# A change to a kernel

A Trainium2 kernel in raw Bass. Each change is traced through the code before it is run; then its result is given, and at the end why.

## The inputs

From the reference program:

~~~python
kernel_name = 'mk_seq_postln_d1_jaxref_r8_1f3d50'
~~~

The reference program's inputs, by name, type and shape:

~~~text
L0_attn_x: float32 [1, 2048, 128]
L0_attn_Wq: float32 [128, 1024]
L0_attn_Wk: float32 [128, 1024]
L0_attn_Wv: float32 [128, 256]
L0_attn_Wa: float32 [128, 8]
L0_attn_Wb: float32 [128, 8]
L0_attn_Wg: float32 [128, 256]
L0_attn_Wo: float32 [256, 128]
L0_attn_A_log: float32 [8]
L0_attn_dt_bias: float32 [8]
L0_attn_conv_q: float32 [1024, 4]
L0_attn_conv_k: float32 [1024, 4]
L0_attn_conv_v: float32 [256, 4]
L0_attn_o_norm_w: float32 [32]
L0_ffn_k0: bool [256, 512]
L0_ffn_k1: bool [512, 512]
L0_ffn_k2: bool [512, 128]
L0_ffn_s0: float32 []
L0_ffn_s1: float32 []
L0_ffn_s2: float32 []
~~~

## The kernel

This version passes the check below. Parts that the changes do not touch are left out, as marked.

~~~python
from contextlib import ExitStack
import concourse.bass as bass
from concourse import mybir
F32 = mybir.dt.float32
F16 = mybir.dt.float16
U8 = mybir.dt.uint8
ALU = mybir.AluOpType
ACT = mybir.ActivationFunctionType
AX = mybir.AxisListType
P = 128
C = 64
B = 32
GT = 512
TPG = GT // P
CPG = GT // C
# ... lines 16 to 18 left out
EARLY = 36
LN_EXP = "natural_log_exp_and_others"
LN2 = 0.6931471805599453
def weave(a, b):
    at = sorted([((k + 0.5) / len(a), 0, k) for k in range(len(a))] + [((k + 0.5) / len(b), 1, k) for k in range(len(b))])
    return [(a, b)[which][k] for _, which, k in at]
def order(groups, heads):
    def project(s):
        if s >= groups:
            return []
        out = []
        for i in range(2 * heads):
            out += [("begin", s, i), ("proj", s, i)]
            if i >= 2:
                out.append(("norm2", s, i - 2))
# ... lines 34 to 77 stand in the diff
                  k0, k1, k2, s0, s1, s2, out):
    T, D = x.shape
    H = A_log.shape[0]
    VD = Wv.shape[1] // H
    HV = H * VD
    F = k1.shape[0]
    assert D == P and Wq.shape[1] == H * P and HV == 2 * P and F == 4 * P and T % GT == 0
    NT = T // P
    NG = T // GT
    NP = 2 * H + 2
    HH = H // 2
    steps = order(NG, H)
# ... lines 90 to 99 stand in the diff
            return ctx.enter_context(nc.sbuf_tensor(name, shape, dt))
        def sem(name):
            return ctx.enter_context(nc.semaphore(name))
        bank = [ctx.enter_context(nc.psum_tensor(f"bank{i}", [P, 512], F32)) for i in range(8)]
        proj_bank, ring_bank, norm_bank = bank[0:2], (bank[2], bank[3], bank[6]), bank[7]
        read_ps = bank[4][:, 0:HV]
        state_ps = bank[4][:, HV:2 * HV]
# ... lines 107 to 115 left out
        wg = sb("wg", [P, HV])
        wab = sb("wab", [P, 2 * H])
        wo = sb("wo", [P, 2, P])
# ... lines 119 to 121 left out
        s_in = sb("s_in", [P, 3])
        s_work = sb("s_work", [P, 6])
        w0 = sb("w0", [P, F], F16)
        w1 = sb("w1", [P, 4, F], F16)
        w2 = sb("w2", [P, 4, P], F16)
# ... lines 127 to 131 left out
        kq = [sb(f"kq{i}", [P, H, TPG, 4 * C]) for i in range(2)]
# ... lines 133 to 143 left out
        unit = sb("unit", [P, B, B])
# ... lines 145 to 149 left out
        gate = [sb(f"gate{i}", [P, TPG, HV]) for i in range(2)]
        keyd = sb("keyd", [P, 2, H, P])
        state = sb("state", [P, 2, HV])
# ... lines 153 to 156 left out
        sol = sb("sol", [P, HV])
        o_t = sb("o_t", [P, TPG, HV])
# ... lines 159 to 183 left out
        k0_raw = k_raw[:, 0:2 * F].rearrange("p (a f) -> p a f", a=2)
        k1_raw = k_raw[:, 2 * F:6 * F].rearrange("p (a f) -> p a f", a=4)
        k2_raw = k_raw[:, 6 * F:6 * F + 4 * P].rearrange("p (a f) -> p a f", a=4)
# ... lines 187 to 189 left out
        w0_raw = amat[:, 3, :, :].rearrange("p h t -> p (h t)").bitcast(F16).rearrange("p (a f) -> p a f", a=2)
        scratch = nc.dram_tensor("scratch", (2, 2, P, B * B), F32, kind="Internal").ap()
        ld_x = [sem(f"ld_x{q}") for q in range(4)]
        ld_taps = [sem(f"ld_taps{q}") for q in range(5)]
        ld_w, ld_small, ld_mlp = sem("ld_w"), sem("ld_small"), sem("ld_mlp")
        consts = sem("consts")
        pool_done = sem("pool_done")
        dve_done = sem("dve_done")
        act_done = sem("act_done")
        xt_ps, xt_done = sem("xt_ps"), sem("xt_done")
# ... lines 200 to 206 stand in the diff
        rows_done = sem("rows_done")
        n2_max, log_done, norms_done, cneg_done = sem("n2_max"), sem("log_done"), sem("norms_done"), sem("cneg_done")
        gate_act, gate_done = sem("gate_act"), sem("gate_done")
# ... lines 210 to 216 stand in the diff
        keyd_done = sem("keyd_done")
        read_done, gp_step, rhs_done = sem("read_done"), sem("gp_step"), sem("rhs_done")
        solve_done, sol_done, state_mm, state_done, stateg_done = (sem("solve_done"), sem("sol_done"),
                                                                   sem("state_mm"), sem("state_done"),
                                                                   sem("stateg_done"))
        outs_done, o_done = sem("outs_done"), sem("o_done")
        rms_step, rms_ln, rms_done, o_ready = sem("rms_step"), sem("rms_ln"), sem("rms_done"), sem("o_ready")
        ot_done, ln_step, ln_ln, rstd_done, xn_done = (sem("ot_done"), sem("ln_step"),
                                                                sem("ln_ln"), sem("rstd_done"), sem("xn_done"))
        xh_done, xlo_done, h_hi, h_lo = sem("xh_done"), sem("xlo_done"), sem("h_hi"), sem("h_lo")
        y_step, y_ln, y_rstd, fin_done = sem("y_step"), sem("y_ln"), sem("y_rstd"), sem("fin_done")
        xres_in = [sem(f"xres_in{i}") for i in range(2)]
        stored = [sem(f"stored{i}") for i in range(2)]
        NCONST = 12
        N_SMALL, N_W, N_MLP = 9, 3, 3
# ... lines 232 to 241 left out
        def wait_ring(eng, step):
            eng.wait_ge(ring_done, ring_use[step] + 1)
            return ring_bank[ring_use[step] % 3]
        def bank_read(step):
            name, s, i = step
            tile = TPG * s + i
            return {"logs": (n2_max, s + 1), "gate": (gate_act, TPG // 2 * s + i + 1),
# ... lines 249 to 255 stand in the diff
        def _(sp):
            for q in range(4):
                sp.dma_start(x_in[:, 4 * q:4 * q + 4, :],
                             x[4 * q * P:(4 * q + 4) * P, :].rearrange("(n p) d -> p n d", p=P)).then_inc(ld_x[q], 16)
            sp.dma_start(wab[:, 0:H], Wa).then_inc(ld_small, 16)
            sp.dma_start(wab[:, H:2 * H], Wb).then_inc(ld_small, 16)
# ... lines 262 to 267 stand in the diff
            n = HH * P * TAPS
            for half in range(2):
                for w, conv in enumerate((conv_k, conv_q)):
                    sp.dma_start(taps_qk[:, w, half * n:(half + 1) * n],
# ... lines 272 to 284 stand in the diff
                    u = (4 * j + b) * H
                    sp.dma_start(scratch[0, s % 2, u:u + H, :].rearrange("h (i t) -> i h t", t=B),
                                 nmat[b * B:(b + 1) * B, j, :, b % 2 * B:(b % 2 + 1) * B]).then_inc(unit_out, 16)
            for name, s, i in steps:
                if name == "scores" and i % 2:
                    to_units(s, i // 2)
# ... lines 291 to 326 stand in the diff
            def then_next(ins):
                n_done[0] += 1
                ins.then_inc(pool_done, 1)
                pool.wait_ge(pool_done, n_done[0])
# ... lines 331 to 354 left out
            for a in range(2):
                half = slice(C * a, C * a + C)
                for w in range(2):
                    last = nc.gpsimd.tensor_copy(tri_kq[half, a, w, :], tri[half, :])
                if a == 0:
                    then_next(last)
            last.then_inc(consts, 1)
# ... lines 362 to 378 stand in the diff
                m, w = i // 2, i % 2
                pool.wait_ge(silu_done, NP * s + i + 1)
                if i >= 2:
                    pool.wait_ge(n2_done, 2 * H * s + i - 1)
                elif s > 0:
                    pool.wait_ge(ring_done, ring_use[("vals", s - 1, 1)] + 1)
# ... lines 385 to 388 left out
                nc.gpsimd.tensor_tensor(dst, src, src, ALU.mult).then_inc(sq_done, 1)
            def gates(s, jj):
                pool.wait_ge(gate_act, TPG // 2 * s + jj + 1)
                both = gate[s % 2][:, 2 * jj:2 * jj + 2, :].rearrange("p a (h v) -> p (a h) v", v=VD)
                nc.gpsimd.tensor_tensor(both, both, onw[:, :].unsqueeze(1).to_broadcast([P, 2 * H, VD]), ALU.mult
                                        ).then_inc(gate_done, 1)
            def decay(s, j):
                tile = TPG * s + j
                if tile >= 1:
                    pool.wait_ge(darg_done, tile)
                nc.gpsimd.tensor_tensor(g_tri[:, :, :], over(tile_heads(g, tile), C),
                                        tri[:, :].unsqueeze(1).to_broadcast([P, H, C]), ALU.mult
                                        ).then_inc(gtri_done, 1)
                pool.wait_ge(cneg_done, s + 1)
                if tile >= 2:
                    pool.wait_ge(scores_done, 2 * (tile - 1))
                    pool.wait_ge(dend_done, tile - 1)
                nc.gpsimd.tensor_tensor(dec[:, tile % 2], over(tile_heads(cneg, j), C),
                                        later[:, :].unsqueeze(1).to_broadcast([P, H, C]), ALU.add
                                        ).then_inc(dmask_done, 1)
            def stateg(c):
                if c > 0:
                    pool.wait_ge(state_done, c)
                nc.gpsimd.tensor_tensor(heads(state_g[:, :]), heads(state[:, c % 2, :]),
                                        over(tile_heads(decay_end[:, c % 2], c // 2), VD), ALU.mult
                                        ).then_inc(stateg_done, 1)
# ... lines 415 to 426 stand in the diff
        def _(act):
            nc.scalar.preload_act_table_set(LN_EXP)
# ... lines 429 to 431 left out
            act.wait_ge(ld_small, 16 * N_SMALL + 16)
            nc.scalar.activation(neg_a[:, :], neg_a[:, :], ACT.Exp).then_inc(ea_done, 1)
# ... lines 434 to 437 left out
            def cum():
# ... lines 439 to 441 left out
                nc.scalar.activation(decay_end[:, :, :], bank[6][:, 0:2 * P].rearrange("p (a n) -> p a n", a=2),
                                     ACT.Exp).then_inc(dg_done, 1)
            def proj(s, i):
# ... lines 445 to 452 left out
                if s >= 2:
                    act.wait_ge(read_done, CPG * (s - 1))
# ... lines 455 to 469 left out
            def logs(s):
# ... lines 471 to 482 left out
            def decay(s, j):
# ... lines 484 to 490 left out
            def cross1(s, j):
                tile = TPG * s + j
                ps = wait_ring(act, ("cross1", s, j))
                if tile >= 1:
                    act.wait_ge(ring_done, ring_use[("cross2", (tile - 1) // TPG, (tile - 1) % TPG)] + 1)
                for a in range(2):
                    rows = slice(C * a + B, C * a + C)
                    last = nc.scalar.activation(z21[rows], ps[rows, 0:HV].rearrange("p (h t) -> p h t", t=B), ACT.Copy)
                last.then_inc(z21_done, 1)
            def cross2(s, j):
                ps = wait_ring(act, ("cross2", s, j))
                for a in range(2):
                    rows = slice(C * a, C * a + B)
                    last = nc.scalar.activation(umat[rows, j, :, B:C],
                                                ps[rows, 0:HV].rearrange("p (h t) -> p h t", t=B), ACT.Copy,
                                                scale=-1.0)
                last.then_inc(u12_done, 1)
            def solve(s, i):
                c = CPG * s + i
                rows = slice(C * (c % 2), C * (c % 2) + C)
                act.wait_ge(solve_done, c + 1)
# ... lines 512 to 518 stand in the diff
                nc.scalar.activation(orms[:, :], oss[:, :], ACT.Ln, scale=1.0 / VD, bias=eps[:, 0:1]
# ... lines 520 to 540 stand in the diff
            def up(s, j):
                tile = TPG * s + j
                ps = wait_ring(act, ("up", s, j))
                if tile >= 1:
                    act.wait_ge(ring_done, ring_use[("mid", (tile - 1) // TPG, (tile - 1) % TPG)] + 1)
                nc.scalar.activation(h1[:, 0, :], ps[:, :], ACT.Relu).then_inc(h_hi, 1)
            def mid(s, j):
                tile = TPG * s + j
                ps = wait_ring(act, ("mid", s, j))
# ... lines 550 to 556 stand in the diff
                nc.scalar.activation(rstd[:, :], mv[:, 1:2], ACT.Ln, bias=eps[:, 0:1]).then_inc(y_ln, 1)
# ... lines 558 to 564 stand in the diff
                elif name == "cum":
                    cum()
                elif name in do:
                    do[name](s, i)
        @block.vector
        def _(dve):
            n_done = [0]
            def then_next(ins):
                n_done[0] += 1
                ins.then_inc(dve_done, 1)
                dve.wait_ge(dve_done, n_done[0])
            vec = nc.vector
            dve.wait_ge(ld_small, 16 * N_SMALL + 16)
# ... lines 578 to 585 left out
            vec.tensor_scalar(s_work[:, 5:6], s_work[:, 4:5], s_in[:, 2:3], None, ALU.mult).then_inc(sgn_done, 1)
# ... lines 587 to 594 left out
            for i in range(NP):
                m, w = i // 2, i % 2
                src = wqk_raw[:, w, m * P:(m + 1) * P] if m < H else wv_raw[:, w * P:(w + 1) * P]
                dve.wait_ge(ld_taps[2 * (m // HH) + w if m < H else 4], 16)
# ... lines 599 to 620 left out
            def logs(s):
# ... lines 622 to 636 left out
            def vals(s, jj):
# ... lines 638 to 645 left out
            def decay(s, j):
                tile = TPG * s + j
                ps = wait_ring(dve, ("decay", s, j))
                dve.wait_ge(dmask_done, tile + 1)
                vec.tensor_tensor(dec[:, tile % 2], ps[:, :].rearrange("p (h t) -> p h t", t=C),
                                             dec[:, tile % 2], ALU.add).then_inc(darg_done, 1)
            def scores(s, i):
                j, hh = i // 2, i % 2
                tile = TPG * s + j
                hs = slice(HH * hh, HH * hh + HH)
                ps = wait_ring(dve, ("scores", s, i))[:, :].rearrange("p (h w t) -> p h w t", w=2, t=C)
                dve.wait_ge(dec_done, tile + 1)
                if s >= 1:
                    dve.wait_ge(unit_out, 16 * 4 * TPG * s)
                    dve.wait_ge(ring_done, ring_use[("cross1", s - 1, TPG - 1)] + 1)
                    dve.wait_ge(outs_done, CPG * s)
                vec.tensor_tensor(nmat[:, j, hs, :], ps[:, :, 0, :], dec[:, tile % 2, hs, :], ALU.mult)
                vec.tensor_tensor(amat[:, j, hs, :], ps[:, :, 1, :], dec[:, tile % 2, hs, :],
                                             ALU.mult).then_inc(scores_done, 1)
            def invert(s, t):
                base = 63 * s
                if t == 1:
                    dve.wait_ge(unit_in, 16 * (s + 1))
                    vec.memset(unit[:, :, :].rearrange("p i t -> p (i t)")[:, 0:B * B:B + 1], 1.0).then_inc(inv_step, 1)
                dve.wait_ge(inv_step, base + 2 * t - 1)
                cut = prod[:, 0:t * t].rearrange("p (r i) -> p r i", i=t)
                vec.tensor_tensor(cut, unit[:, 0:t, 0:t], unit[:, 0:t, t].unsqueeze(1).to_broadcast([P, t, t]),
                                  ALU.mult).then_inc(inv_step, 1)
                dve.wait_ge(inv_step, base + 2 * t)
# ... lines 675 to 681 stand in the diff
                    rows = slice(C * a, C * a + B)
                    last = vec.transpose(t11[rows], umat[rows, j, :, 0:B])
                last.then_inc(t11_done, 1)
            def keys(s, i):
                j, hh = i // 2, i % 2
                tile = TPG * s + j
                ps = wait_ring(dve, ("keys", s, i))
                dve.wait_ge(dend_done, tile + 1)
                if tile >= 2:
                    dve.wait_ge(state_mm, 2 * (tile - 1))
# ... lines 692 to 695 left out
            def read(s, i):
                c = CPG * s + i
                a, tile = c % 2, c // 2
                rows = slice(C * a, C * a + C)
                dve.wait_ge(read_done, c + 1)
                k_rows = slice(C * (1 - a), C * (2 - a))
                vec.tensor_tensor(heads(gpk[rows, :]), heads(read_ps[k_rows, :]),
                                  over(tile_heads(decay_kq[k_rows, a], tile), VD), ALU.mult).then_inc(gp_step, 1)
                vec.tensor_tensor(heads(gpq[rows, :]), heads(read_ps[rows, :]),
                                  over(tile_heads(decay_kq[rows, a], tile), VD), ALU.mult).then_inc(gp_step, 1)
                dve.wait_ge(gp_step, 2 * c + 1)
                dve.wait_ge(nv_done, TPG // 2 * (s + 1))
                if c >= 2:
                    dve.wait_ge(solve_done, c - 1)
                vec.tensor_tensor(rhs[rows, :], nv[rows, tile % TPG, :], gpk[rows, :], ALU.subtract
                                  ).then_inc(rhs_done, 1)
            def new_state(s, i):
                c = CPG * s + i
                dve.wait_ge(state_mm, c + 1)
                dve.wait_ge(stateg_done, c + 1)
                vec.tensor_tensor(state[:, (c + 1) % 2, :], state_ps, state_g[:, :], ALU.add).then_inc(state_done, 1)
            def outs(s, i):
                c = CPG * s + i
                tile = c // 2
                rows = slice(C * (c % 2), C * (c % 2) + C)
                dve.wait_ge(outs_done, c + 1)
# ... lines 722 to 728 stand in the diff
                tile = TPG * s + j
                o = o_t[:, tile % TPG, :]
                dve.wait_ge(o_done, 2 * tile + 2)
                dve.wait_ge(norms_done, s + 1)
                vec.tensor_tensor(heads(o), heads(o), over(tile_heads(inv_q[s % 2], j), VD), ALU.mult
                                  ).then_inc(rms_step, 1)
                dve.wait_ge(rms_step, 3 * tile + 1)
                vec.tensor_tensor(osq[:, :], o, o, ALU.mult).then_inc(rms_step, 1)
                dve.wait_ge(rms_step, 3 * tile + 2)
# ... lines 738 to 743 stand in the diff
                vec.tensor_tensor(heads(o), heads(o), over(orms[:, :], VD), ALU.mult).then_inc(o_ready, 1)
            def layer_stats(src, step_sem, base):
                vec.bn_stats(stats[:, :], src).then_inc(step_sem, 1)
                dve.wait_ge(step_sem, base + 2)
# ... lines 748 to 766 stand in the diff
            def hidden(name, s, j, buf):
                ps = wait_ring(dve, (name, s, j))
                dve.wait_ge(h_hi, 2 * (TPG * s + j) + (2 if name == "mid" else 1))
                vec.scalar_tensor_tensor(out=buf[:, 1, :], in0=ps[:, :], scalar=0.0, in1=buf[:, 0, :],
                                                    op0=ALU.max, op1=ALU.subtract).then_inc(h_lo, 1)
            def down(s, j):
                tile = TPG * s + j
                ps = wait_ring(dve, ("down", s, j))
                vec.scalar_tensor_tensor(out=x3[:, :], in0=ps[:, 0:P], scalar=s_work[:, 5:6],
                                                    in1=xn[:, tile % 2, :], op0=ALU.mult, op1=ALU.add
# ... lines 777 to 782 stand in the diff
                    dve.wait_ge(stored[tile % 2], 16 * (tile // 2))
# ... lines 784 to 790 stand in the diff
                    logs(s)
                elif name == "cum":
                    cum()
                elif name in ("up", "mid"):
                    hidden(name, s, i, h1 if name == "up" else h2)
                elif name in do:
                    do[name](s, i)
        @block.tensor
        def _(pe):
            mm = nc.tensor.matmul
# ... lines 801 to 806 left out
            pe.wait_ge(ld_small, 16 * N_SMALL + 16)
# ... lines 808 to 813 left out
            def cum():
                pe.wait_ge(consts, 2)
                pe.wait_ge(g_done, 1)
# ... lines 817 to 823 left out
            def take_ring(step):
                n = ring_use[step]
                if n >= 3:
                    pe.wait_ge(*bank_read(ring_steps[n - 3]))
                elif n == 2:
                    pe.wait_ge(dg_done, 1)
                return ring_bank[n % 3]
# ... lines 831 to 851 left out
            def logs(s, _):
# ... lines 853 to 864 left out
            def vals(s, jj):
# ... lines 866 to 872 left out
            def decay(s, j):
# ... lines 874 to 877 left out
            def scores(s, i):
                j, hh = i // 2, i % 2
# ... lines 880 to 888 left out
                last.then_inc(ring_done, 1)
            def cross1(s, j):
# ... lines 891 to 897 left out
                last.then_inc(ring_done, 1)
            def cross2(s, j):
                ps = take_ring(("cross2", s, j))
                pe.wait_ge(z21_done, TPG * s + j + 1)
                for a in range(2):
                    src, dst = slice(C * a + B, C * a + C), slice(C * a, C * a + B)
                    for h in range(H):
                        last = mm(ps[dst, h * B:(h + 1) * B], z21[src, h, :], umat[src, j, h, B:C],
                                  start=True, stop=True)
                last.then_inc(ring_done, 1)
            def keys(s, i):
                j, hh = i // 2, i % 2
                ps = take_ring(("keys", s, i))
                for h in range(HH):
# ... lines 912 to 925 stand in the diff
                pe.wait_ge(rhs_done, c + 1)
                pe.wait_ge(u12_done, c // 2 + 1)
                if c >= 1:
                    pe.wait_ge(o_done, c)
                for h in range(H):
# ... lines 931 to 946 stand in the diff
                for h in range(H):
# ... lines 948 to 973 stand in the diff
                        last = mm(ps[:, cols], w0[:, cols], xh[:, part, :], start=(part == 0), stop=(part == 1))
                last.then_inc(ring_done, 1)
            def mid(s, j):
                ps = take_ring(("mid", s, j))
                pe.wait_ge(h_lo, 2 * (TPG * s + j) + 1)
                for f in range(4):
                    cols = slice(f * P, (f + 1) * P)
# ... lines 981 to 984 left out
                last.then_inc(ring_done, 1)
            def down(s, j):
                ps = take_ring(("down", s, j))
                pe.wait_ge(h_lo, 2 * (TPG * s + j) + 2)
                for k in range(4):
                    for part in range(2):
                        last = mm(ps[:, 0:P], h2[:, part, k * P:(k + 1) * P], w2[:, k, :],
# ... lines 992 to 999 stand in the diff
                elif name in do:
                    do[name](s, i)
_NAMES = ("L0_attn_x L0_attn_Wq L0_attn_Wk L0_attn_Wv L0_attn_Wa L0_attn_Wb L0_attn_Wg L0_attn_Wo L0_attn_A_log "
          "L0_attn_dt_bias L0_attn_conv_q L0_attn_conv_k L0_attn_conv_v L0_attn_o_norm_w L0_ffn_k0 L0_ffn_k1 "
          "L0_ffn_k2 L0_ffn_s0 L0_ffn_s1 L0_ffn_s2").split()
def kernel(**inputs):
# ... lines 1006 to 1010 left out
    for name in _NAMES:
# ... lines 1012 to 1017 left out
        args.append(nc.dram_tensor(f"in_{name}", a.shape, mybir.dt.from_np(a.dtype), kind="ExternalInput").ap())
    T, D = arrays["in_L0_attn_x"].shape
    args.append(nc.dram_tensor("out", (T, D), F32, kind="ExternalOutput").ap())
# ... lines 1021 to 1023 left out
~~~

## The check

Each version is built for the chip and then run in the instruction-level simulator with its race detector on. The run must end, and the outputs must be finite and agree with the reference within bounds. A version can fail by a data race, a semaphore race, a deadlock, NaN or inf, wrong values, a read of memory that it has not written, or a refusal by the build. The simulator fills memory that was never written with NaN and refuses most reads of bytes that still belong to an earlier tile.

## Change 1, to the kernel above

~~~diff
--- before.py
+++ after.py
@@ -34,44 +34,41 @@
         out += [("norm2", s, i) for i in (2 * heads - 2, 2 * heads - 1)]
         out += [(name, s, i) for i in (2 * heads, 2 * heads + 1) for name in ("begin", "proj")]
         return out + [("gate", s, jj) for jj in range(TPG // 2)]
-    def solve_for(s):
-        first = [("logs", s, 0)] + [("vals", s, jj) for jj in range(TPG // 2)]
-        for j in range(TPG):
-            first.append(("decay", s, j))
-            for hh in range(2):
-                first.append(("scores", s, 2 * j + hh))
-        first.append(("units", s, 0))
-        second = [("invert", s, t) for t in range(1, B)] + [("blocks", s, 0)]
-        third = []
-        for j in range(TPG):
-            third += [("turn", s, j), ("cross1", s, j), ("cross2", s, j)]
-        return first, second, third
-    def recur(s, cs):
-        out = []
-        for c in cs:
-            if c % 2 == 0:
-                out += [("keys", s, c), ("keys", s, c + 1)]
-            out += [("read", s, c), ("solve", s, c), ("state", s, c), ("outs", s, c)]
-        return out
-    def finish(s, j):
-        return [(name, s, j) for name in ("rms", "mix", "ln1", "up", "mid", "down")]
     def prepare(s):
         if s >= groups:
             return []
-        first, second, third = solve_for(s)
-        ahead = project(s + 1)[:EARLY]
+        first = [("logs", s, 0)] + [("vals", s, jj) for jj in range(TPG // 2)]
+        blocks = []
+        for j in range(TPG):
+            blocks.append(("decay", s, j))
+            for hh in range(2):
+                blocks.append(("scores", s, 2 * j + hh))
+        blocks.append(("units", s, 0))
         if s > 0:
-            first = first[:3] + weave(first[3:], finish(s - 1, TPG - 1))
-        return first + (weave(second, ahead) if ahead else second) + third
+            blocks = weave(blocks, finish(s - 1, TPG - 1))
+        invert = [("invert", s, t) for t in range(1, B)] + [("blocks", s, 0)]
+        return first + blocks + weave(invert, project(s + 1)[:EARLY])
+    def recur(s, j):
+        c = 2 * j
+        out = [("keys", s, c), ("keys", s, c + 1), ("read_half", s, c), ("read", s, c)]
+        if j == 0:
+            out += [("turn", s, 0), ("cross1", s, 0), ("cross2", s, 0)]
+        out += [("solve", s, c), ("state_half", s, c), ("state", s, c), ("outs", s, c)]
+        if j + 1 < TPG:
+            out += [("turn", s, j + 1), ("cross1", s, j + 1)]
+        out += [("read_half", s, c + 1), ("read", s, c + 1)]
+        if j + 1 < TPG:
+            out.append(("cross2", s, j + 1))
+        return out + [("solve", s, c + 1), ("state_half", s, c + 1), ("state", s, c + 1), ("outs", s, c + 1)]
+    def finish(s, j):
+        return [(name, s, j) for name in ("rms", "gated", "turn_o", "mix", "ln1", "split", "up", "mid", "down", "ln2")]
     steps = project(0) + [("cum", 0, 0)] + prepare(0)
     for s in range(groups):
         ahead = project(s + 1)[EARLY:]
         n = -(-len(ahead) // TPG)
         for j in range(TPG):
-            part = ahead[j * n:(j + 1) * n] + (finish(s, j - 1) if j else [])
-            if j and len(ahead):
-                part = weave(ahead[j * n:(j + 1) * n], finish(s, j - 1))
-            steps += weave(recur(s, (2 * j, 2 * j + 1)), part) if part else recur(s, (2 * j, 2 * j + 1))
+            part = weave(ahead[j * n:(j + 1) * n], finish(s, j - 1) if j else [])
+            steps += weave(recur(s, j), part)
         steps += prepare(s + 1)
     return steps + finish(groups - 1, TPG - 1)
 def post_ln_block(nc, x, Wq, Wk, Wv, Wa, Wb, Wg, Wo, A_log, dt_bias, conv_q, conv_k, conv_v, o_norm_w,
@@ -90,10 +87,8 @@
     ring_use = {}
     for st in steps:
         name, s, i = st
-        if name in ("logs", "gate", "vals", "decay", "scores", "cross1", "cross2", "keys", "mix", "ln1", "up", "mid", "down"):
+        if name in ("logs", "gate", "vals", "decay", "scores", "cross1", "cross2", "keys", "turn_o", "mix", "split", "up", "mid", "down"):
             ring_use[st] = len(ring_use)
-            if name == "mix":
-                ring_use[("mix2", s, i)] = len(ring_use)
     ring_steps = list(ring_use)
     with ExitStack() as ctx:
         def sb(name, shape, dt=F32):
@@ -200,7 +195,7 @@
         z_ps, cum_ps = sem("z_ps"), sem("cum_ps")
         mag_done, lnp_done, g_done, lnb_done, dg_done = (sem("mag_done"), sem("lnp_done"), sem("g_done"),
                                                          sem("lnb_done"), sem("dg_done"))
-        ea_done, mlpw_done, sgn_done = sem("ea_done"), sem("mlpw_done"), sem("sgn_done")
+        ea_done, mlpw_step, mlpw_done, sgn_done = sem("ea_done"), sem("mlpw_step"), sem("mlpw_done"), sem("sgn_done")
         proj_done, wtap_done = sem("proj_done"), sem("wtap_done")
         silu_done, sq_done, n2_done = sem("silu_done"), sem("sq_done"), sem("n2_done")
         ring_done = sem("ring_done")
@@ -210,7 +205,9 @@
         gtri_done, dmask_done, darg_done, dec_done, dend_done = (sem("gtri_done"), sem("dmask_done"),
                                                                  sem("darg_done"), sem("dec_done"), sem("dend_done"))
         scores_done = sem("scores_done")
-        unit_out, unit_in, block_out, block_in = sem("unit_out"), sem("unit_in"), sem("block_out"), sem("block_in")
+        unit_out, unit_in = sem("unit_out"), sem("unit_in")
+        block_out = [sem(f"block_out{j}") for j in range(TPG)]
+        block_in = [sem(f"block_in{j}") for j in range(TPG)]
         inv_step = sem("inv_step")
         t11_done, z21_done, u12_done, nv_done = sem("t11_done"), sem("z21_done"), sem("u12_done"), sem("nv_done")
         zero_done = sem("zero_done")
@@ -249,7 +246,7 @@
                     "vals": (nv_done, TPG // 2 * s + i + 1), "decay": (darg_done, tile + 1),
                     "scores": (scores_done, 2 * TPG * s + i + 1), "keys": (keyd_done, 2 * TPG * s + i + 1),
                     "cross1": (z21_done, tile + 1), "cross2": (u12_done, tile + 1),
-                    "mix": (ot_done, tile + 1), "mix2": (ln_step, 3 * tile + 1), "ln1": (xlo_done, tile + 1),
+                    "turn_o": (ot_done, tile + 1), "mix": (ln_step, 3 * tile + 1), "split": (xlo_done, tile + 1),
                     "up": (h_lo, 2 * tile + 1), "mid": (h_lo, 2 * tile + 2), "down": (y_step, 3 * tile + 1)}[name]
         block = ctx.enter_context(nc.Block())
         @block.sync
@@ -262,6 +259,10 @@
             sp.dma_start(bias_ab[:, 0:H], dt_bias.partition_broadcast(P)).then_inc(ld_small, 16)
             sp.dma_start(neg_a[:, :], A_log.partition_broadcast(P)).then_inc(ld_small, 16)
             sp.dma_start(onw[:, :], o_norm_w.partition_broadcast(P)).then_inc(ld_small, 16)
+            sp.dma_start(wg[:, :], Wg).then_inc(ld_small, 16)
+            sp.dma_start(wo[:, :, :], Wo.rearrange("(a p) n -> p a n", p=P)).then_inc(ld_small, 16)
+            for n, s_n in enumerate((s0, s1, s2)):
+                sp.dma_start(s_in[:, n:n + 1], s_n.partition_broadcast(P)).then_inc(ld_small, 16)
             sp.dma_start(wqk_raw[:, 0, :], Wk).then_inc(ld_w, 16)
             sp.dma_start(wqk_raw[:, 1, :], Wq).then_inc(ld_w, 16)
             sp.dma_start(wv_raw, Wv).then_inc(ld_w, 16)
@@ -272,13 +273,9 @@
                                  conv.rearrange("c j -> (c j)")[half * n:(half + 1) * n].partition_broadcast(P)
                                  ).then_inc(ld_taps[2 * half + w], 16)
             sp.dma_start(taps_v, conv_v.rearrange("c j -> (c j)").partition_broadcast(P)).then_inc(ld_taps[4], 16)
-            sp.dma_start(wg[:, :], Wg).then_inc(ld_small, 16)
-            for n, s_n in enumerate((s0, s1, s2)):
-                sp.dma_start(s_in[:, n:n + 1], s_n.partition_broadcast(P)).then_inc(ld_small, 16)
             sp.dma_start(k0_raw, k0.rearrange("(a p) f -> p a f", p=P)).then_inc(ld_mlp, 16)
             sp.dma_start(k1_raw, k1.rearrange("(a p) f -> p a f", p=P)).then_inc(ld_mlp, 16)
             sp.dma_start(k2_raw, k2.rearrange("(a p) f -> p a f", p=P)).then_inc(ld_mlp, 16)
-            sp.dma_start(wo[:, :, :], Wo.rearrange("(a p) n -> p a n", p=P)).then_inc(ld_small, 16)
             def to_units(s, j):
                 sp.wait_ge(scores_done, 2 * (TPG * s + j) + 2)
                 for b in range(4):
@@ -291,36 +288,41 @@
                 elif name == "units":
                     sp.wait_ge(unit_out, 16 * 4 * TPG * (s + 1))
                     if s == 0:
-                        sp.wait_ge(mlpw_done, 1)
+                        sp.wait_ge(mlpw_done, 2)
                     else:
-                        sp.wait_ge(block_out, 16 * s)
+                        for j in range(TPG):
+                            sp.wait_ge(block_out[j], 16 * s)
                     sp.dma_start(unit[:, :, :].rearrange("p i t -> p (i t)"), scratch[0, s % 2]).then_inc(unit_in, 16)
                 elif name == "blocks":
                     sp.wait_ge(inv_step, 63 * (s + 1))
-                    sp.dma_start(scratch[1, s % 2], unit[:, :, :].rearrange("p i t -> p (i t)")).then_inc(block_out, 16)
-                    sp.wait_ge(block_out, 16 * (s + 1))
+                    for j in range(TPG):
+                        us = slice(4 * H * j, 4 * H * (j + 1))
+                        sp.dma_start(scratch[1, s % 2, us], unit[us, :, :].rearrange("p i t -> p (i t)")
+                                     ).then_inc(block_out[j], 16)
                     if s >= 1:
                         sp.wait_ge(solve_done, CPG * s)
                     sp.wait_ge(zero_done, 1)
                     for j in range(TPG):
+                        sp.wait_ge(block_out[j], 16 * (s + 1))
                         for b in range(4):
                             u = (4 * j + b) * H
                             sp.dma_start(umat[b * B:(b + 1) * B, j, :, b % 2 * B:(b % 2 + 1) * B],
                                          scratch[1, s % 2, u:u + H, :].rearrange("h (i t) -> i h t", t=B)
-                                         ).then_inc(block_in, 16)
+                                         ).then_inc(block_in[j], 16)
                 elif name == "rms":
                     tile = TPG * s + i
                     if tile >= 2:
                         sp.wait_ge(ln_step, 3 * (tile - 2) + 1)
                     sp.dma_start(xres[:, tile % 2, :], x[tile * P:(tile + 1) * P, :]).then_inc(xres_in[tile % 2], 16)
-                elif name == "down":
+                elif name == "ln2":
                     tile = TPG * s + i
                     sp.wait_ge(fin_done, tile + 1)
                     sp.dma_start(out[tile * P:(tile + 1) * P, :], fin[:, tile % 2, :]).then_inc(stored[tile % 2], 16)
             for i in range(2):
                 sp.wait_ge(stored[i], 16 * NT // 2)
             sp.wait_ge(unit_out, 16 * 4 * TPG * NG)
-            sp.wait_ge(block_out, 16 * NG)
+            for j in range(TPG):
+                sp.wait_ge(block_out[j], 16 * NG)
         @block.gpsimd
         def _(pool):
             n_done = [0]
@@ -362,17 +364,28 @@
             pool.wait_ge(consts, 2)
             pool.wait_ge(wtap_done, NP)
             nc.gpsimd.memset(umat[:, :, :, :], 0.0).then_inc(zero_done, 1)
-            def mlp_weights():
-                pool.wait_ge(ld_mlp, 16 * N_MLP)
-                pool.wait_ge(sgn_done, 1)
-                pool.wait_ge(dg_done, 1)
-                then_next(nc.gpsimd.tensor_scalar(w0_raw, k0_raw, 2.0, None, ALU.mult))
-                then_next(nc.gpsimd.tensor_tensor(w0[:, :], w0_raw[:, 0, :], w0_raw[:, 1, :], ALU.subtract))
-                nc.gpsimd.tensor_scalar(w2[:, :, :], k2_raw, 2.0, -1.0, ALU.mult, ALU.add)
-                then_next(nc.gpsimd.tensor_scalar(w1[:, :, :], k1_raw, 2.0, -1.0, ALU.mult, ALU.add))
-                nc.gpsimd.tensor_scalar(w0[:, :], w0[:, :], s_work[:, 1:2], None, ALU.mult)
-                nc.gpsimd.tensor_scalar(w1[:, :, :], w1[:, :, :], s_work[:, 3:4], None, ALU.mult
-                                        ).then_inc(mlpw_done, 1)
+            def mlp_weights(part):
+                if part == 0:
+                    pool.wait_ge(ld_mlp, 16 * N_MLP)
+                    pool.wait_ge(sgn_done, 1)
+                    nc.gpsimd.tensor_scalar(w0_raw, k0_raw, 2.0, None, ALU.mult).then_inc(mlpw_step, 1)
+                elif part == 1:
+                    pool.wait_ge(mlpw_step, 1)
+                    nc.gpsimd.tensor_tensor(w0[:, :], w0_raw[:, 0, :], w0_raw[:, 1, :], ALU.subtract
+                                            ).then_inc(mlpw_step, 1)
+                elif part == 2:
+                    pool.wait_ge(mlpw_step, 2)
+                    nc.gpsimd.tensor_scalar(w0[:, :], w0[:, :], s_work[:, 1:2], None, ALU.mult)
+                    nc.gpsimd.tensor_scalar(w2[:, :, :], k2_raw, 2.0, -1.0, ALU.mult, ALU.add)
+                elif part < 5:
+                    ks = slice(2 * (part - 3), 2 * (part - 2))
+                    nc.gpsimd.tensor_scalar(w1[:, ks, :], k1_raw[:, ks, :], 2.0, -1.0, ALU.mult, ALU.add
+                                            ).then_inc(mlpw_step, 1)
+                elif part < 7:
+                    ks = slice(2 * (part - 5), 2 * (part - 4))
+                    pool.wait_ge(mlpw_step, part - 2)
+                    nc.gpsimd.tensor_scalar(w1[:, ks, :], w1[:, ks, :], s_work[:, 3:4], None, ALU.mult
+                                            ).then_inc(mlpw_done, 1)
             def squares(s, i):
                 if i >= 2 * H:
                     return
@@ -415,12 +428,12 @@
             for name, s, i in steps:
                 if name == "proj":
                     squares(s, i)
+                    if s == 0 and i % 2 and i >= 3:
+                        mlp_weights((i - 3) // 2)
                 elif name == "gate":
                     gates(s, i)
                 elif name == "decay":
                     decay(s, i)
-                elif name == "logs" and s == 0:
-                    mlp_weights()
                 elif name == "read":
                     stateg(CPG * s + i)
         @block.scalar
@@ -512,7 +525,7 @@
                 if c >= 2:
                     act.wait_ge(outs_done, c - 1)
                 nc.scalar.activation(sol[rows, :], solve_ps[rows, :], ACT.Copy).then_inc(sol_done, 1)
-            def rms(s, j):
+            def gated(s, j):
                 tile = TPG * s + j
                 nc.scalar.preload_act_table_set(LN_EXP)
                 act.wait_ge(rms_step, 3 * tile + 3)
@@ -520,21 +533,23 @@
                                      ).then_inc(rms_ln, 1)
                 act.wait_ge(rms_ln, tile + 1)
                 nc.scalar.activation(orms[:, :], orms[:, :], ACT.Exp, scale=-0.5).then_inc(rms_done, 1)
-            def mix(s, j):
-                tile = TPG * s + j
-                ps = wait_ring(act, ("mix", s, j))
+            def turn_o(s, j):
+                tile = TPG * s + j
+                ps = wait_ring(act, ("turn_o", s, j))
                 if tile >= 1:
-                    act.wait_ge(ring_done, ring_use[("mix2", (tile - 1) // TPG, (tile - 1) % TPG)] + 1)
+                    act.wait_ge(ring_done, ring_use[("mix", (tile - 1) // TPG, (tile - 1) % TPG)] + 1)
                 nc.scalar.activation(oT[:, :, :], ps[:, 0:HV].rearrange("p (a t) -> p a t", a=2), ACT.Copy
-                                                ).then_inc(ot_done, 1)
+                                     ).then_inc(ot_done, 1)
+            def ln1(s, j):
+                tile = TPG * s + j
                 nc.scalar.preload_act_table_set(LN_EXP)
                 act.wait_ge(ln_step, 3 * tile + 3)
                 nc.scalar.activation(rstd[:, :], mv[:, 1:2], ACT.Ln, bias=eps[:, 0:1]).then_inc(ln_ln, 1)
                 act.wait_ge(ln_ln, tile + 1)
                 nc.scalar.activation(rstd[:, :], rstd[:, :], ACT.Exp, scale=-0.5).then_inc(rstd_done, 1)
-            def ln1(s, j):
-                tile = TPG * s + j
-                ps = wait_ring(act, ("ln1", s, j))
+            def split(s, j):
+                tile = TPG * s + j
+                ps = wait_ring(act, ("split", s, j))
                 if tile >= 1:
                     act.wait_ge(ring_done, ring_use[("up", (tile - 1) // TPG, (tile - 1) % TPG)] + 1)
                 nc.scalar.activation(xh[:, 0, :], ps[:, 0:P], ACT.Copy).then_inc(xh_done, 1)
@@ -550,7 +565,7 @@
                 if tile >= 1:
                     act.wait_ge(ring_done, ring_use[("down", (tile - 1) // TPG, (tile - 1) % TPG)] + 1)
                 nc.scalar.activation(h2[:, 0, :], ps[:, :], ACT.Relu).then_inc(h_hi, 1)
-            def down(s, j):
+            def ln2(s, j):
                 tile = TPG * s + j
                 nc.scalar.preload_act_table_set(LN_EXP)
                 act.wait_ge(y_step, 3 * tile + 3)
@@ -558,7 +573,8 @@
                 act.wait_ge(y_ln, tile + 1)
                 nc.scalar.activation(rstd[:, :], rstd[:, :], ACT.Exp, scale=-0.5).then_inc(y_rstd, 1)
             do = {"proj": proj, "gate": gates, "decay": decay, "cross1": cross1, "cross2": cross2,
-                  "solve": solve, "rms": rms, "mix": mix, "ln1": ln1, "up": up, "mid": mid, "down": down}
+                  "solve": solve, "gated": gated, "turn_o": turn_o, "ln1": ln1, "split": split, "up": up, "mid": mid,
+                  "ln2": ln2}
             for name, s, i in steps:
                 if name == "logs":
                     logs(s)
@@ -675,7 +691,7 @@
                 vec.tensor_reduce(unit[:, 0:t, t], cut, AX.X, ALU.add, negate=True).then_inc(inv_step, 1)
             def turn(s, j):
                 tile = TPG * s + j
-                dve.wait_ge(block_in, 16 * 4 * TPG * (s + 1))
+                dve.wait_ge(block_in[j], 16 * 4 * (s + 1))
                 if tile >= 1:
                     dve.wait_ge(z21_done, tile)
                 for a in range(2):
@@ -722,7 +738,7 @@
                 dve.wait_ge(gp_step, 2 * c + 2)
                 if s >= 1:
                     dve.wait_ge(o_ready, tile - TPG + 1)
-                    dve.wait_ge(ring_done, ring_use[("mix", s - 1, i // 2)] + 1)
+                    dve.wait_ge(ring_done, ring_use[("turn_o", s - 1, i // 2)] + 1)
                 vec.tensor_tensor(o_t[rows, tile % TPG, :], outs_ps[rows, :], gpq[rows, :], ALU.add
                                   ).then_inc(o_done, 1)
             def rms(s, j):
@@ -738,6 +754,9 @@
                 if tile >= 1:
                     dve.wait_ge(rms_done, tile)
                 vec.tensor_reduce(oss[:, :], heads(osq[:, :]), AX.X, ALU.add).then_inc(rms_step, 1)
+            def gated(s, j):
+                tile = TPG * s + j
+                o = o_t[:, tile % TPG, :]
                 dve.wait_ge(gate_done, TPG // 2 * (s + 1))
                 then_next(vec.tensor_tensor(o, o, gate[s % 2][:, j, :], ALU.mult))
                 dve.wait_ge(rms_done, tile + 1)
@@ -748,19 +767,21 @@
                 vec.bn_aggr(mv[:, :], stats[:, :]).then_inc(step_sem, 1)
             def mix(s, j):
                 tile = TPG * s + j
-                ps = wait_ring(dve, ("mix2", s, j))
+                ps = wait_ring(dve, ("mix", s, j))
                 dve.wait_ge(xres_in[tile % 2], 16 * (tile // 2 + 1))
                 vec.tensor_tensor(x1[:, :], ps[:, 0:P], xres[:, tile % 2, :], ALU.add
                                              ).then_inc(ln_step, 1)
                 dve.wait_ge(ln_step, 3 * tile + 1)
                 layer_stats(x1[:, :], ln_step, 3 * tile)
+            def ln1(s, j):
+                tile = TPG * s + j
                 dve.wait_ge(ln_step, 3 * tile + 3)
                 dve.wait_ge(rstd_done, tile + 1)
                 vec.tensor_scalar(xn[:, j % 2, :], x1[:, :], mv[:, 0:1], rstd[:, 0:1], ALU.subtract, ALU.mult
                                   ).then_inc(xn_done, 1)
-            def ln1(s, j):
-                tile = TPG * s + j
-                ps = wait_ring(dve, ("ln1", s, j))
+            def split(s, j):
+                tile = TPG * s + j
+                ps = wait_ring(dve, ("split", s, j))
                 dve.wait_ge(xh_done, tile + 1)
                 vec.tensor_tensor(xh[:, 1, :], ps[:, 0:P], xh[:, 0, :], ALU.subtract
                                              ).then_inc(xlo_done, 1)
@@ -777,6 +798,8 @@
                                                     ).then_inc(y_step, 1)
                 dve.wait_ge(y_step, 3 * tile + 1)
                 layer_stats(x3[:, :], y_step, 3 * tile)
+            def ln2(s, j):
+                tile = TPG * s + j
                 dve.wait_ge(y_step, 3 * tile + 3)
                 dve.wait_ge(y_rstd, tile + 1)
                 if tile >= 2:
@@ -784,7 +807,8 @@
                 vec.tensor_scalar(fin[:, tile % 2, :], x3[:, :], mv[:, 0:1], rstd[:, 0:1], ALU.subtract, ALU.mult
                                   ).then_inc(fin_done, 1)
             do = {"decay": decay, "scores": scores, "invert": invert, "turn": turn, "keys": keys,
-                  "read": read, "state": new_state, "outs": outs, "rms": rms, "mix": mix, "ln1": ln1, "down": down,
+                  "read": read, "state": new_state, "outs": outs, "rms": rms, "gated": gated, "mix": mix, "ln1": ln1,
+                  "split": split, "down": down, "ln2": ln2,
                   "vals": vals}
             for name, s, i in steps:
                 if name == "logs":
@@ -912,14 +936,19 @@
                     last = nc.tensor.transpose(ps[:, h * P:(h + 1) * P],
                                                kq[s % 2][:, HH * hh + h, j, C:3 * C], ident[:, :])
                 last.then_inc(ring_done, 1)
-            def read(s, i):
+            def read_heads(s, i, hs):
+                c = CPG * s + i
+                for h in hs:
+                    last = mm(read_ps[:, h * VD:(h + 1) * VD], kq[s % 2][:, h, i // 2, i % 2 * P:(i % 2 + 1) * P],
+                              state[:, c % 2, h * VD:(h + 1) * VD], start=True, stop=True)
+                return last
+            def read_half(s, i):
                 c = CPG * s + i
                 if c > 0:
                     pe.wait_ge(state_done, c)
-                for h in range(H):
-                    last = mm(read_ps[:, h * VD:(h + 1) * VD], kq[s % 2][:, h, i // 2, i % 2 * P:(i % 2 + 1) * P],
-                              state[:, c % 2, h * VD:(h + 1) * VD], start=True, stop=True)
-                last.then_inc(read_done, 1)
+                read_heads(s, i, range(HH))
+            def read(s, i):
+                read_heads(s, i, range(HH, H)).then_inc(read_done, 1)
             def solve(s, i):
                 c = CPG * s + i
                 rows = slice(C * (c % 2), C * (c % 2) + C)
@@ -931,16 +960,21 @@
                     last = mm(solve_ps[rows, h * VD:(h + 1) * VD], umat[rows, i // 2, h, :],
                               rhs[rows, h * VD:(h + 1) * VD], start=True, stop=True)
                 last.then_inc(solve_done, 1)
-            def new_state(s, i):
+            def state_heads(s, i, hs):
                 c = CPG * s + i
                 rows = slice(C * (c % 2), C * (c % 2) + C)
+                for h in hs:
+                    last = mm(state_ps[:, h * VD:(h + 1) * VD], keyd[rows, c // 2 % 2, h, :],
+                              sol[rows, h * VD:(h + 1) * VD], start=True, stop=True)
+                return last
+            def state_half(s, i):
+                c = CPG * s + i
                 pe.wait_ge(sol_done, c + 1)
                 pe.wait_ge(gp_step, 2 * c + 2)
                 pe.wait_ge(keyd_done, 2 * (c // 2) + 2)
-                for h in range(H):
-                    last = mm(state_ps[:, h * VD:(h + 1) * VD], keyd[rows, c // 2 % 2, h, :],
-                              sol[rows, h * VD:(h + 1) * VD], start=True, stop=True)
-                last.then_inc(state_mm, 1)
+                state_heads(s, i, range(HH))
+            def new_state(s, i):
+                state_heads(s, i, range(HH, H)).then_inc(state_mm, 1)
             def outs(s, i):
                 c = CPG * s + i
                 rows = slice(C * (c % 2), C * (c % 2) + C)
@@ -948,26 +982,28 @@
                     last = mm(outs_ps[rows, h * VD:(h + 1) * VD], amat[rows, i // 2, h, :],
                               sol[rows, h * VD:(h + 1) * VD], start=True, stop=True)
                 last.then_inc(outs_done, 1)
-            def mix(s, j):
-                tile = TPG * s + j
-                ps = take_ring(("mix", s, j))
+            def turn_o(s, j):
+                tile = TPG * s + j
+                ps = take_ring(("turn_o", s, j))
                 pe.wait_ge(o_ready, tile + 1)
                 for w in range(2):
                     last = nc.tensor.transpose(ps[:, w * P:(w + 1) * P], o_t[:, tile % TPG, w * P:(w + 1) * P], ident[:, :])
                 last.then_inc(ring_done, 1)
-                ps = take_ring(("mix2", s, j))
+            def mix(s, j):
+                tile = TPG * s + j
+                ps = take_ring(("mix", s, j))
                 pe.wait_ge(ot_done, tile + 1)
                 for w in range(2):
                     last = mm(ps[:, 0:P], oT[:, w, :], wo[:, w, :], start=(w == 0), stop=(w == 1))
                 last.then_inc(ring_done, 1)
-            def ln1(s, j):
-                ps = take_ring(("ln1", s, j))
+            def split(s, j):
+                ps = take_ring(("split", s, j))
                 pe.wait_ge(xn_done, TPG * s + j + 1)
                 nc.tensor.transpose(ps[:, 0:P], xn[:, j % 2, :], ident[:, :]).then_inc(ring_done, 1)
             def up(s, j):
                 ps = take_ring(("up", s, j))
                 pe.wait_ge(xlo_done, TPG * s + j + 1)
-                pe.wait_ge(mlpw_done, 1)
+                pe.wait_ge(mlpw_done, 2)
                 for f in range(4):
                     cols = slice(f * P, (f + 1) * P)
                     for part in range(2):
@@ -992,8 +1028,8 @@
                                   start=(k == 0 and part == 0), stop=(k == 3 and part == 1))
                 last.then_inc(ring_done, 1)
             do = {"begin": begin, "proj": proj, "norm2": norm2, "logs": logs, "gate": gates, "vals": vals, "decay": decay, "scores": scores,
-                  "cross1": cross1, "cross2": cross2, "keys": keys, "read": read, "solve": solve,
-                  "state": new_state, "outs": outs, "mix": mix, "ln1": ln1, "up": up, "mid": mid, "down": down}
+                  "cross1": cross1, "cross2": cross2, "keys": keys, "read_half": read_half, "read": read, "solve": solve,
+                  "state_half": state_half, "state": new_state, "outs": outs, "turn_o": turn_o, "mix": mix, "split": split, "up": up, "mid": mid, "down": down}
             for name, s, i in steps:
                 if name == "cum":
                     cum()
~~~

### Trace

1. Hunks in order.
- `order`: `solve_for` goes. `recur` is now per tile, with `turn`/`cross1`/`cross2` inside it and `read_half`/`state_half` steps. `finish` has ten steps.
- `ring_use`: `turn_o`, `mix`, `split` replace `mix`, `mix2`, `ln1`.
- Semaphores: new `mlpw_step`, and per-tile lists `block_out[j]`, `block_in[j]`. `bank_read` is renamed to match.
- Sync: `wg`, `wo`, `s_in` loads move earlier. Waits use `mlpw_done` 2 and per-tile block semaphores, and the store moves to `ln2`.
- Pool: `mlp_weights(part)` runs in the projection steps. Its `dg_done` wait and its call at `logs` go.
- Scalar, vector: `gated`, `turn_o`, `ln1`, `split`, `ln2` are split out. `turn` waits on `block_in[j]`.
- Tensor: read and state are split in halves; the dispatch tables are extended.

2. Sizes. The scores view, HH * 2 * 64 = 512, gives HH = 4, H = 8, NP = 18, VD = 32, CPG = 8, TPG = 4.

3. Small loads. Printed `ld_small` increments: wab 2, bias 1, neg_a 1, onw 1, wg 1, wo 1, scalars 3, which is 10. The wait `16 * N_SMALL + 16` = 160 = 10 * 16. The set is unchanged and only its order moved; `wg` and `wo` are their own tensors.

4. Does `mlp_weights(part)` run every part? Odd i from 3 to 17 gives parts 0 to 7. Part 7 matches no branch. `mlpw_step` becomes 1 (part 0), 2 (part 1), 3 and 4 (parts 3 and 4). Part 5 waits for 3 and part 6 for 4. `mlpw_done` reaches 2, which `up` and `units` wait for. The w0 scaling follows `mlpw_step` 2. Every part is reached, with attainable counts.

5. Is `w0_raw` (amat slot 3, 8*64*4 = 2048 B = 2*512 fp16) finished before `scores(0, 6)` writes it? Part 2 waits for part 1's read, and Pool's `decay` comes later with `dmask_done`, on which the decay chain to `dec_done` hangs. Closed by `dmask_done`, which the vector engine waits for in `decay`. Any other alias of these bytes is in left-out lines.

6. Per-tile block traffic. `us = slice(32*j, 32*j+32)`, and reads use u = (4j+b)*8 up to 32j+31, inside the slice. Each tile gets 4 DMAs, 64 counts, and `turn` waits `16 * 4 * (s + 1)`. Can group s+1 add to a count still being waited on? Its DMAs follow `inv_step` 63*(s+2), which the vector queue reaches after `turn(s, 3)`. No. `unit` is reloaded only after all four `block_out[j]` reach 16*s.

7. Order of turn and crosses. For T = 4s+j, `turn` waits `z21_done` ≥ T, from the previous `cross1`, already earlier in the steps. `cross1` on the scalar queue waits for the ring of the previous `cross2`. For j = 0 to 1: cross2(0) precedes solve(0), then turn(1), cross1(1), read(1), cross2(1), solve(1). The first solve of tile 1 comes later and waits `u12_done` 2. For group s, tile 0, cross2(s-1,3) lies in recur(s-1,2). No wait points at a later step.

8. Split matmuls in bank 4. `read_half(c)` waits `state_done` c, so the vector engine has left `state_ps`. `state_half(c)` waits `gp_step` 2c+2, so both reads of `read_ps` are over. Between halves no other engine has a permitted bank 4 access: `read` waits `read_done` and `new_state` waits `state_mm`, both incremented by the second half. Each head is its own `start=True, stop=True`, so clearing bits harms no partial sum. The woven steps use other banks.

9. Finish chain. rms reaches `rms_step` 3t+3; scalar gated produces `rms_done` t+1; vector gated produces `o_ready`; turn_o produces `ot_done`; mix gives `ln_step` 3t+1 to 3t+3; then ln1, split, up, mid, down, ln2. `gated` redefines `o`. `mv` and `rstd` are reused only after the vector engine has waited on `rstd_done` or `y_rstd`. `outs` now waits on the `turn_o` ring of the previous group, the last reader of `o_t`. Ring readers: `turn_o` by `ot_done`, `mix` by `ln_step` 3t+1, `split` by `xlo_done`, each incremented after its read.

10. Removed waits on Pool. The old call at `logs` held `ld_mlp`, `sgn_done` and `dg_done`. The first two are kept in part 0. What did `dg_done` order besides the weights? Pool next runs `decay(0, 0)`: with tile = 0 there is no `darg_done` wait, and the first instruction reads `over(tile_heads(g, tile), C)`. The `cneg_done` wait comes only after that read.

11. Who writes `g`, and what now orders it before Pool? Tensor `cum` waits `g_done` 1 before using g, and scalar `cum` increments `dg_done` after exponentiating the bank 6 results. So `dg_done` ≥ 1 implied g written, and Pool inherited that. Now Pool's printed waits before this read are `pool_done`, `consts`, `wtap_done`, `silu_done`, `n2_done`, `ld_mlp`, `sgn_done`, `mlpw_step` and `gate_act` 2. The scalar gates come before `("cum", 0, 0)` in the steps, so `gate_act` says nothing about cum. None names `g_done` or anything after cum.

12. The g writer is in left-out lines. Vector has its own `cum()` step, after projection, while the printed exponent output into `decay_end` and its bank 6 read belong to scalar. If g is finished in vector's cum, nothing orders it before Pool. If it is finished before the wtap loop, `wtap_done` 18 would cover it. Engines run independently and synchronise only through semaphores, as the Trainium skill's architecture overview states, so queue timing closes nothing.

13. Is `decay_end` in `stateg(0)` exposed too? Pool has by then waited `cneg_done` 1, produced in the logs step after cum. That one appears ordered. The exposure is only the first `g_tri`; tile 1 onward is behind `darg_done`.

14. Weighing. Schedule, ring, block and bank changes hold. The strongest fault is the lost `dg_done` edge before Pool's first read of `g`: a write/read pair in SBUF with no printed order. The hidden placement of g's writer leaves room for a pass. The forecast is a data race on `g`.

Verdict before the run: it fails with a data race (chance of passing: 36 in 100).

### Result

The version failed with a data race.

~~~text
RaceCondition: Single-core race (core 0)
READ(g) without proper synchronization with prior op WRITE(g) which is DVE instruction #30, but this READ is only synchronized with DVE instructions through #28.
Prior Instruction I-1813 : DVE TensorScalarPtr wait:S[ea_done]>=1 out=[dt.float32@g_set:[[128, 128], [1, 128]]] in=[dt.float32@g_set:[[128, 128], [1, 128]], -1, dt.float32@neg_a_set:[[8, 128], [0, 16], [1, 8]]] op0=AluOpType.mult reverse0=False op1=AluOpType.mult reverse1=False apply_transpose=False is_tensor_scalar_addr=False is_scalar_tensor_tensor=True is_tensor_tensor_scan=False negate_second_output=False  update:S[dve_done]++1
Current Instruction I-460 :  PL TensorTensor out=[dt.float32@g_tri_set:[[512, 128], [1, 512]]] in=[dt.float32@g_set:[[128, 128], [1, 8], [0, 64]], dt.float32@tri_set:[[64, 128], [0, 8], [1, 64]]] op=AluOpType.mult  update:S[gtri_done]++1
~~~

## Trying a fix

Steps 10 to 12 found this: DVE instruction #30 (I-1813) writes `g`, Pool's I-460 reads it into `g_tri`, with DVE synchronized only through #28. Waiting for `dg_done` in `decay` at tile 0 restores the lost edge and leaves the early weight parts free.

~~~diff
--- before.py
+++ after.py
@@ -410,4 +410,6 @@
                 if tile >= 1:
                     pool.wait_ge(darg_done, tile)
+                else:
+                    pool.wait_ge(dg_done, 1)
                 nc.gpsimd.tensor_tensor(g_tri[:, :, :], over(tile_heads(g, tile), C),
                                         tri[:, :].unsqueeze(1).to_broadcast([P, H, C]), ALU.mult
~~~

From `decay(0, 0)` on, Pool again has the order that the passing kernel gave it, since `vals` holds no Pool work. The `cum` step precedes `decay` on every engine, so no cycle should arise. What remains is the early `mlp_weights`: it no longer waits for `cum`, and an alias of `k_raw` or `w0_raw` in left-out lines could still race later. That is the smaller risk, as steps 5 and 9 otherwise hold. Chance of passing: 84 in 100.

The patched version passed the check.

The run confirms that waiting for `dg_done` at tile 0 removes the race and that the check finds no second fault behind it; the patched version was not run on a chip. The patch cures the fault, with more order than the `g` read needs: the first `g_tri` also waits for tensor and scalar `cum`. The early weight parts stay. The forecast's risk of an alias rested on left-out lines.

## Why change 1 failed

The rule comes from the message and the code: Pool must wait on something that follows the last write of `g` before its first `g_tri` multiply.

Before the change, `dg_done` covered `g` only indirectly: tensor `cum` starts behind `pe.wait_ge(g_done, 1)`, and scalar `cum` increments `dg_done` after its exponential. On a chip the engines run independently and meet only through semaphores, as the Trainium skill's architecture overview states, so Pool could read unfinished `g` there too; whether it would in a given run was not tested.

The trace in hindsight. Steps 10 and 11 decided it, and both hold. Recounted, the 10 small loads (160), parts 0 to 7 with `mlpw_step` reaching 4, the 64 counts per tile and `gate_act` 2 all hold.

Step 12 rested on left-out lines, leaving open where `g` is last written. The message names a write of `g` that lies beyond what Pool's waits cover, so `wtap_done` does not save it; the message does not say whether a later write follows.

The patched version adds only the `dg_done` wait at tile 0, and its pass supports the closures of the block, ring and bank 4 doubts as far as the checker sees. It does not test step 13's reading on its own, because Pool now waits for the write of `decay_end` directly.

To carry over. When a helper is moved or split and one of its waits is dropped, list what later instructions on that engine relied on that wait, including data it covered only through other engines, and check the first trip, where guards such as `if tile >= 1` skip the other waits.
